# A change to a kernel

A Trainium2 kernel in raw Bass. Each change is traced through the code before it is run; then its result is given, and at the end why.

## The inputs

The reference program's inputs, by name, type and shape:

~~~text
x: float32 [3125, 64]
src: int32 [100000]
dst: int32 [100000]
edge_type_100: int32 [100000]
L0_gnn_W1: float32 [64, 64]
L0_gnn_b1: float32 [64]
L0_gnn_g1: float32 [64]
L0_gnn_be1: float32 [64]
L0_gnn_rm1: float32 [64]
L0_gnn_rv1: float32 [64]
L0_gnn_W2: float32 [64, 64]
L0_gnn_b2: float32 [64]
L0_gnn_g2: float32 [64]
L0_gnn_be2: float32 [64]
L0_gnn_rm2: float32 [64]
L0_gnn_rv2: float32 [64]
L1_gnn_W1: float32 [128, 128]
L1_gnn_b1: float32 [128]
L1_gnn_W2: float32 [128, 64]
L1_gnn_b2: float32 [64]
L2_gnn_init_rel: float32 [100, 64]
L2_gnn_c1_w_in: float32 [64, 128]
L2_gnn_c1_w_out: float32 [64, 128]
L2_gnn_c1_w_loop: float32 [64, 128]
L2_gnn_c1_w_rel: float32 [64, 128]
L2_gnn_c1_loop_rel: float32 [1, 64]
L2_gnn_c1_bias: float32 [128]
L2_gnn_c1_gamma: float32 [128]
L2_gnn_c1_beta: float32 [128]
L2_gnn_c2_w_in: float32 [128, 64]
L2_gnn_c2_w_out: float32 [128, 64]
L2_gnn_c2_w_loop: float32 [128, 64]
L2_gnn_c2_w_rel: float32 [128, 64]
L2_gnn_c2_loop_rel: float32 [1, 128]
L2_gnn_c2_bias: float32 [64]
L2_gnn_c2_gamma: float32 [64]
L2_gnn_c2_beta: float32 [64]
L3_gnn_W: float32 [64, 64]
L3_gnn_b: float32 [64]
L3_gnn_gamma: float32 [64]
L3_gnn_beta: float32 [64]
~~~

## The kernel

This version passes the check below. Parts that the changes do not touch are left out, as marked.

~~~python
from contextlib import ExitStack
import numpy as np
import concourse.bass as bass
from concourse import mybir
F32 = mybir.dt.float32
BF16 = mybir.dt.bfloat16
I32 = mybir.dt.int32
I16 = mybir.dt.int16
U16 = mybir.dt.uint16
ALU = mybir.AluOpType
ACT = mybir.ActivationFunctionType
AX = mybir.AxisListType
P = 128
NODES = 3125
BLOCKS = 25
LO = NODES // BLOCKS
# ... lines 17 to 20 left out
COLS = 2 * HC
LAST = HALF - (P - 1) * HC
UNUSED = P * HC - HALF
BUCKETS = 2 * BLOCKS
HT = 392
TILES = 2 * HT
GROUP = 4
GROUPS = TILES // GROUP
HS = 416
SPANS = 2 * HS
SPAN_GROUPS = SPANS // GROUP
KEPT = 64
SLOTS = HT * P
BANK = 512
BANKS = -(-NODES // BANK)
RELS = 100
# ... lines 37 to 42 left out
NQ = 2 * QUADS
# ... lines 44 to 46 left out
WIN = 20
WC = WIN * BLOCKS
NW = -(-NODES // WIN)
PITCH = NW * WIN
EIGHT = 8
PAIRS = 2 * NQ
DST_RING = 8
SRC_RING = 6
BANKS_USED = 7
AT_ONCE = 28
# ... lines 57 to 60 left out
CHUNKS = -(-NODES // CHUNK)
SEEN = NW * NQ
BLOCKS5 = 5
EVEN = LO // 16 * 16
ROWS = (slice(0, EVEN), slice(EVEN, LO))
# ... lines 66 to 72 stand in the diff
    im0 = im.copy()
    im[:, 0] = np.cos(np.pi * np.arange(d))
    fwd = np.concatenate([re, im], 1)
    neg = -re
    neg[:, 0] = im[:, 0]
    rel = np.concatenate([re, im0, neg], 1)
# ... lines 79 to 82 left out
def constants():
# ... lines 84 to 95 left out
    for d in (64, 128):
        fwd, rel, inv = dft(d)
# ... lines 98 to 101 left out
        self.sem = ctx.enter_context(nc.semaphore(name))
        self.base = 0
class Chain:
    def __init__(self, eng, signal):
        self.eng, self.of, self.n, self.turn = eng, signal, signal.base, 0
    def __call__(self, ins):
        self.n += 1
        ins.then_inc(self.of.sem, 1)
        self.eng.wait_ge(self.of.sem, self.n + self.turn)
    def looped(self, count, per):
        self.turn = 0
        self.n += (count - 1) * per
    def close(self):
        self.of.base = self.n
def gnn_stack(nc, a, out):
    ctx = ExitStack()
    with ctx:
        used = {}
        def sb(name, shape, dt, c=ctx):
            used[name] = used.get(name, 0) + 1
            if used[name] > 1:
                name = f"{name}_{used[name]}"
            return c.enter_context(nc.sbuf_tensor(name, shape, dt))
        def signal(name):
            return Signal(ctx, nc, name)
        psum = ctx.enter_context(nc.psum_tensor("psum", [P, 8 * BANK], F32))
        load = signal("load")
        store = signal("store")
        vec = signal("vec")
# ... lines 131 to 177 left out
        ident, before = cst[:, 0:P], cst[:, P:2 * P]
# ... lines 179 to 193 left out
        dinv_half = sb("dinv_half", [LO, BLOCKS, 2], F32)
# ... lines 195 to 197 left out
        row_i = sb("row_i", [P, COLS], I32, records)
# ... lines 199 to 214 left out
        with sort:
# ... lines 216 to 228 left out
            base = sb("base", [P, 2, BLOCKS], F32, sort)
# ... lines 230 to 259 left out
            with together() as block:
                @block.sync
                def _(sp):
                    sp.dma_start(cst[:], a["const_small"]).then_inc(load.sem, 16)
                    n = 1
                    for t, name in ((src_i, "src"), (dst_i, "dst"), (typ_i, "edge_type_100")):
                        for h in range(2):
# ... lines 267 to 269 left out
                            for rows in (slice(0, EVEN), slice(EVEN, P - 1)):
                                sp.dma_start(t[rows, h * HC:(h + 1) * HC], full[rows, :]).then_inc(load.sem, 16)
                            sp.dma_start(t[P - 1:P, h * HC:h * HC + LAST], rest).then_inc(load.sem, 16)
                            n += 3
                    for t, name in ((nat_src_i, "src"), (nat_dst_i, "dst")):
                        for h in range(2):
# ... lines 276 to 278 left out
                            for rows in (slice(0, QUADS - 2), slice(QUADS - 2, QUADS - 1)):
                                sp.dma_start(t[rows, h, :], full[rows, :]).then_inc(load.sem, 16)
                            sp.dma_start(t[QUADS - 1:QUADS, h, 0:QLAST], rest).then_inc(load.sem, 16)
# ... lines 282 to 290 left out
            with together() as block:
                @block.vector
                def _(dve):
# ... lines 294 to 315 left out
                    def bases(h):
                        bank = (6 + h) * BANK
# ... lines 318 to 384 left out
                def _(pe):
                    for h in range(2):
                        bank = (6 + h) * BANK
# ... lines 388 to 392 left out
                    for i, of in enumerate((n_lo, n_key, n_blk)):
                        for h in range(2):
                            for c in range(QUAD):
                                turn = nc.tensor.transpose(
# ... lines 397 to 469 left out
        with ExitStack() as t2:
# ... lines 471 to 477 left out
            src_made, src_squared, dst_made, blk_made, counted, added = (
# ... lines 479 to 778 left out
        with ExitStack() as t1:
            QUARTER = P // 4
            ones_b = sb("ones_b", [P, QUARTER], BF16, t1)
            share = sb("share", [P, 1], F32, t1)
# ... lines 783 to 786 left out
            with together() as block:
# ... lines 788 to 807 left out
                def _(pe):
                    wanted = pe.value_load(extra_i[0:1, 0:1], min_val=0, max_val=1)
                    pe.wait_ge(ones_made.sem, 2)
                    for bank in range(BANKS):
# ... lines 812 to 819 left out
                        with pe.If(wanted != 0):
                            with pe.Fori(0, BLOCKS) as s:
                                pe.wait_ge(sums_left_in.sem, s * 16 + (16 + 16 * bank * BLOCKS))
                                pe.sem_inc(passed.sem)
                                nc.tensor.matmul(psum[0:QUARTER, at], ones_b[0:LO, :], left[:, 0:w], start=False, stop=False,
                                                 skip_group_check=True).then_inc(sums_left_used.sem, 1)
# ... lines 826 to 847 left out
        def chunk(c):
            w = min(CHUNK, NODES - c * CHUNK)
            return c * CHUNK, w, range(c * CHUNK // LO, (c * CHUNK + w) // LO)
# ... lines 851 to 864 left out
        def dense(adj, parts12, parts3, ident_b, left, room, own, hidden, weights, post, act_post=None, save=None, read=None,
                  turned=False, begin=None):
            BANKS_IN = 2 if hidden else 4
# ... lines 868 to 872 left out
            with together() as block:
# ... lines 874 to 891 left out
                def _(pe):
                    wanted = pe.value_load(extra_i[0:1, 0:1], min_val=0, max_val=1)
                    def summed(c):
                        first, w, blocks = chunk(c)
                        to = (c % BANKS_IN) * BANK
# ... lines 897 to 900 left out
                        def third(s, at, rhs, half, stop=False):
                            half = slice(half * D, (half + 1) * D)
                            return nc.tensor.matmul(psum[half, at], parts3[:, s, :], rhs, start=False, stop=stop,
                                                    skip_group_check=True)
# ... lines 905 to 939 left out
                    def middle(c):
# ... lines 941 to 1028 left out
        def load_all(pairs):
            with together() as block:
                @block.sync
                def _(sp):
                    for dst, src in pairs:
                        sp.dma_start(dst, src).then_inc(load.sem, 16)
                    sp.wait_ge(load.sem, load.base + 16 * len(pairs))
            load.base += 16 * len(pairs)
        def row(name, n):
# ... lines 1038 to 1054 left out
        def over_blocks(v, n, m):
            return v.rearrange("p (b a) -> p b a", a=1).to_broadcast([LO, n, m])
# ... lines 1057 to 1078 left out
        with ExitStack() as c:
# ... lines 1080 to 1109 left out
            def keep_adjacency(sp, chunks):
                for k in chunks:
                    first, w_, _ = chunk(k)
                    for rows in ROWS:
                        sp.dma_start(saved_chunk(k)[rows, :].rearrange("p (s n) -> p s n", s=BLOCKS),
                                     adj_by_node[rows, :, first:first + w_]).then_inc(kept_adj.sem, 16)
# ... lines 1116 to 1151 left out
        with ExitStack() as c:
# ... lines 1153 to 1169 left out
            with together() as block:
                @block.sync
                def _(sp):
                    for dst, src in weights_in:
                        sp.dma_start(dst, src).then_inc(load.sem, 16)
                    sp.wait_ge(load.sem, load.base + 16 * len(weights_in))
# ... lines 1176 to 1187 left out
                def _(act):
                    act.wait_ge(lowered.sem, lowered.base + 1)
                    nc.scalar.activation(half_root[:], dinv_half[:], ACT.Sqrt).then_inc(act_step.sem, 1)
# ... lines 1191 to 1203 left out
        dense_room.close()
# ... lines 1205 to 1208 left out
        adj_stack.close()
        records.close()
        RING, DEEP = 8, 16
        gathered = [signal(f"gathered{u}") for u in range(DEEP)]
# ... lines 1213 to 1221 stand in the diff
            lead = (HS - HT) // GROUP
            past_half = g - GROUPS // 2
            if past_half < 0:
                return range(g, g + 1)
            if past_half < lead:
                return range(g + past_half, g + past_half + 2)
            return range(g + lead, g + lead + 1) if g < GROUPS - 1 else range(g + lead, SPAN_GROUPS)
        def begin_gathers(d, gx):
            block = Stage(running[0])
            @block.gpsimd
# ... lines 1232 to 1254 stand in the diff
                prod = middle_f32[:, ends:ends + KEPT * d]
# ... lines 1256 to 1265 stand in the diff
                        for g in range(SPAN_GROUPS):
                            if g >= OH_S:
                                act.wait_ge(group_done.sem, g - OH_S + 1 + group_done.base)
                            if g >= 1:
                                act.wait_ge(oh_s_made.sem, g + oh_s_made.base)
                            for k in range(GROUP):
                                t = g * GROUP + k
                                sq = nc.scalar.activation(sq_s[:, k, :], iota[:, 0:LO], ACT.Square,
                                                          bias=lo_s[:, t:t + 1], scale=-1.0)
                            sq.then_inc(squared.sem, 1)
                            act.wait_ge(squared.sem, g + 1 + squared.base)
                            nc.scalar.activation(oh_s[g % OH_S][:], sq_s[:], ACT.Relu, bias=one_col,
                                                 scale=-2.0).then_inc(oh_s_made.sem, 1)
                    @block.sync
                    def _(sp):
                        for g in range(GROUPS):
                            if g >= RING:
                                sp.wait_ge(oh_t_made.sem, g - RING + 1 + oh_t_made.base)
                            sp.dma_start(tb[g % RING][:], types[:, g * GROUP * P:(g + 1) * GROUP * P].to_broadcast([P, GROUP * P])
                                         ).then_inc(typed[g % RING].sem, 16)
                            if g == DEEP and beside is not None:
# ... lines 1287 to 1379 stand in the diff
                typed[u].base += 16 * len(range(u, GROUPS, RING))
        def small_products(jobs):
            with together() as block:
                @block.tensor
                def _(pe):
                    for j, (to, lhs, rhs, turned_, first) in enumerate(jobs):
                        k, m = to.shape
# ... lines 1387 to 1403 left out
        def make_tables(n, d, feat, fwd, make_feat):
            with ExitStack() as c3:
                sc = [sb(f"scaled{n}_{hf}", [LO, BLOCKS, d], F32, c3) for hf in range(2)]
# ... lines 1407 to 1410 left out
                with together() as block:
# ... lines 1412 to 1448 left out
                    def _(act):
# ... lines 1450 to 1454 left out
                        if n == 1:
                            for at in range(2 * NCH):
                                act.wait_ge(typed_in.sem, at + 1)
                                nc.scalar.copy(typ_t[:, at, :], psum[0:CH, at * BANK:at * BANK + P]).then_inc(typed_out.sem, 1)
                    @block.vector
                    def _(dve):
                        v = nc.vector
                        for c in range(CHUNKS):
# ... lines 1463 to 1465 left out
                            for hf in range(2):
                                v.tensor_tensor(sc[hf][:, at, :],
                                                psum[0:LO, (4 + c % 4) * BANK:(4 + c % 4) * BANK + len(blocks) * d].rearrange("p (b f) -> p b f", f=d),
                                                over_blocks(dinv_half[:, at, hf], len(blocks), d), ALU.mult).then_inc(scaled.sem, 1)
# ... lines 1470 to 1477 left out
                    def _(sp):
                        for c in range(CHUNKS):
                            first, w, blocks = chunk(c)
                            at = slice(blocks[0], blocks[-1] + 1)
                            for hf in range(2):
                                sp.wait_ge(scaled.sem, 2 * c + hf + 1 + scaled.base)
                                for rows in ROWS:
                                    sp.dma_start(table_d[d][hf * NODES + first:hf * NODES + first + w, :].rearrange("(b p) f -> p b f", p=LO)[rows, :, :],
                                                 sc[hf][rows, at, :]).then_inc(store.sem, 16)
                        if n == 1:
                            for half in range(2):
                                sp.wait_ge(typed_out.sem, (half + 1) * NCH)
                                sp.dma_start(typ_d[half * HT:(half + 1) * HT, :].rearrange("(c t) p -> t c p", t=CH),
                                             typ_t[:, half * NCH:(half + 1) * NCH, :]).then_inc(store.sem, 16)
                        sp.wait_ge(store.sem, store.base + 64 * CHUNKS + (32 if n == 1 else 0))
            for s in (feat_made, spectra_made):
# ... lines 1494 to 1501 stand in the diff
                first = sb("span_first", [P, 2, B1], F32, c)
                last = sb("span_last", [P, 2, BLOCKS], F32, c)
                both = sb("span_both", [P, 2, 2, B1], F32, c)
                diag = sb("span_diag", [B1, 4, B1], F32, c)
                cols = sb("span_cols", [B1, 4], F32, c)
                reached = sb("span_reached", [B1, 2, HS], BF16, c)
                steps = sb("span_steps", [B1, 2, P], BF16, c)
                ones = sb("span_ones", [B1, P], BF16, c)
                tile_of = sb("span_tile", [P, 2, HS], F32, c)
                less = sb("span_less", [P, 2, HS], F32, c)
                select = sb("span_select", [CH, 2 * NCH, HS], F32, c)
                src_t = sb("span_src_t", [CH, 2 * NCH, P], F32, c)
                row = sb("span_row", [1, 2, HS], F32, c)
                row_i = sb("span_row_i", [1, 2, HS], I32, c)
                src_turned, src_kept, spans_reached, spans_counted, selects_made, spans_read = (
                    signal(n) for n in ("src_turned", "src_kept", "spans_reached", "spans_counted", "selects_made", "spans_read"))
                with together() as block:
# ... lines 1519 to 1546 left out
                    def _(dve):
# ... lines 1548 to 1575 left out
                        for h in range(2):
                            link(v.tensor_tensor(tile_of[:, h, :], span_no[:], psum[:, h * BANK:h * BANK + HS], ALU.subtract))
                            for c_ in range(NCH):
                                link(v.tensor_scalar(select[:, h * NCH + c_, :], tile_of[0:CH, h, :], float(-CH * c_), part[0:CH, :],
                                                     ALU.add, ALU.is_equal))
                            dve.sem_inc(selects_made.sem, 1)
                        for h in range(2):
# ... lines 1583 to 1593 stand in the diff
                                                 less[:, h, :], ALU.add))
                        link.close()
        loop_done, loop_out = signal("loop_done"), signal("loop_out")
        end_scaled, end_turned, end_copied, end_done, end_out, counted = (
            signal(n) for n in ("end_scaled", "end_turned", "end_copied", "end_done", "end_out", "chunk_counted"))
        def comp_layer(c, n, d, m, feat, fwd, rel_in, y_t, norm, rel_next, make_feat, middle_f32, also=[], loaded=None,
                       beside=None, after=None):
            half, W, T = d // 2, 3 * d // 2, 2 * d // P
# ... lines 1602 to 1604 left out
            loop_t = sb(f"loop_term{n}", [m, NODES], F32, c)
            rel_parts = sb(f"rel_parts{n}", [P, 3, W], BF16, c)
            GE = GROUP * d
            gx = [middle_f32[:, u * GE:(u + 1) * GE].rearrange("p (g f) -> p g f", g=GROUP) for u in range(DEEP)]
            make_tables(n, d, feat, fwd, make_feat)
            begin_gathers(d, gx)
            with ExitStack() as c2:
# ... lines 1612 to 1621 left out
                turn = sb(f"loop_turn{n}", [d, d], F32, c2)
# ... lines 1623 to 1649 left out
                with together() as block:
# ... lines 1651 to 1664 left out
                    def _(act):
                        for k in range(CHUNKS):
                            first, w, _ = chunk(k)
                            act.wait_ge(loop_done.sem, k + 1 + loop_done.base)
                            nc.scalar.activation(loop_t[:, first:first + w], psum[0:m, k % 4 * BANK:k % 4 * BANK + w],
# ... lines 1670 to 1680 stand in the diff
                root = sb(f"end_root{n}", [m, 1], F32, c2)
                if after is not None:
                    running[0].sync(after)
                with together() as block:
# ... lines 1685 to 1706 stand in the diff
                        link(v.tensor_scalar(mean_var[:, 1:2], mean_var[:, 1:2], EPS, None, ALU.add))
                        dve.sem_inc(lowered.sem, 1)
                        dve.wait_ge(act_step.sem, act_step.base + 1)
# ... lines 1710 to 1712 left out
                        link(v.tensor_tensor(norm[:, 1:2], norm[:, 1:2], cols[:, 2:3], ALU.add))
                        link.close()
                    @block.tensor
# ... lines 1716 to 1729 stand in the diff
                                w = chunk(k - 1)[1]
# ... lines 1731 to 1737 stand in the diff
                                mm.then_inc(end_done.sem, 1)
                    @block.scalar
                    def _(act):
                        for k in range(CHUNKS):
                            w = chunk(k)[1]
# ... lines 1743 to 1751 stand in the diff
                    s.base += CHUNKS
                act_step.base += 1
                lowered.base += 1
        MIDDLE = 3
        CE = BLOCKS * CHUNK
        read = [signal(f"adj_again_in{c}") for c in range(CHUNKS)]
        with ExitStack() as c:
# ... lines 1759 to 1761 left out
            middle_f32 = adj_middle[:].bitcast(F32)
# ... lines 1763 to 1765 left out
            def bring(sp, c):
                for rows in ROWS:
                    sp.dma_start(again[c][rows, :], saved_chunk(c)[rows, :]).then_inc(read[c].sem, 16)
# ... lines 1769 to 1776 left out
            tables = ExitStack()
            rel = sb("rel", [RELS, D], F32, tables)
            rel2 = sb("rel2", [RELS, 2 * D], F32, tables)
# ... lines 1780 to 1787 stand in the diff
                span_no = sb("span_no", [P, HS], F32, c2)
                def turned_nodes(first, w, turned):
# ... lines 1790 to 1796 stand in the diff
                                                bias=norm1[:, 1:2], scale=norm1[:, 0:1])
                comp_layer(c2, 2, 2 * D, D, y1_t, fwd2[:], rel2[:], y2_t, norm2, None, bent, middle_f32,
                           beside=lambda sp: bring(sp, 0), after=lambda sp: [bring(sp, 1 + k) for k in range(MIDDLE)])
            tables.close()
# ... lines 1801 to 1803 left out
            for k in range(1 + MIDDLE, CHUNKS):
                first, w, _ = chunk(k)
# ... lines 1806 to 1890 left out
            stats = sb("l3_stats", [D, CHUNKS, 6], F32, summing)
# ... lines 1892 to 1896 left out
            y_t = first_f32[0:D, 0:NODES]
# ... lines 1898 to 1901 left out
            with together() as block:
# ... lines 1903 to 1910 left out
                def _(act):
                    for k in range(CHUNKS):
                        first, w_, _ = chunk(k)
                        act.wait_ge(spread.sem, k + 1)
                        nc.scalar.copy(scale_in[:, first:first + w_], psum[0:D, k * BANK:k * BANK + w_]).then_inc(spread_out.sem, 1)
# ... lines 1916 to 2043 left out
~~~

## The check

Each version is built for the chip and then run in the instruction-level simulator with its race detector on. The run must end, and the outputs must be finite and agree with the reference within bounds. A version can fail by a data race, a semaphore race, a deadlock, NaN or inf, wrong values, a read of memory that it has not written, or a refusal by the build. The simulator fills memory that was never written with NaN and refuses most reads of bytes that still belong to an earlier tile.

## Change 1, to the kernel above

~~~diff
--- before.py
+++ after.py
@@ -66,7 +66,7 @@
 assert HT % GROUP == 0 and HT % CH == 0 and NQ % STEP == 0 and PAIRS % AT_ONCE == 0 and PAIRS % BATCH == 0 and QE // 2 < QLAST <= QE
 assert P < NW <= 2 * P and WC <= BANK
 assert HALF <= HT * P and -(-HALF // P) + BLOCKS <= HS and 0 < LAST <= HC and HS % GROUP == 0
-assert SPANS - TILES <= KEPT - 3 * GROUP and (HS - HT) % GROUP == 0 and HT % GROUP == 0
+assert HS % 16 == 0 and SPANS - TILES <= KEPT - 3 * GROUP and (HS - HT) % GROUP == 0 and HT % GROUP == 0
 def dft(d):
     n = np.arange(d)[:, None] * np.arange(d // 2)[None, :] * (2 * np.pi / d)
     re, im = np.cos(n), -np.sin(n)
@@ -1213,9 +1213,10 @@
         typed = [signal(f"typed{u}") for u in range(RING)]
         oh_t_made, oh_s_made = signal("oh_t_made"), signal("oh_s_made")
         rel_done, mult_done, prod_done = signal("rel_done"), signal("mult_done"), signal("prod_done")
-        group_done, squared, sums_added = signal("group_done"), signal("squared"), signal("sums_added")
+        group_done, squared = signal("group_done"), signal("squared")
+        nothing_made, half_kept = signal("nothing_made"), signal("half_kept")
         AHEAD = 3
-        BEHIND = 3
+        TRAIL = 8
         MANY = 4
         OH_S = 8
         def spans_with(g):
@@ -1232,23 +1233,26 @@
             def _(pool):
                 for g in range(GROUPS):
                     if g >= DEEP:
-                        pool.wait_ge(mult_done.sem, g - DEEP + 1 + mult_done.base)
+                        pool.wait_ge(mult_done.sem, 4 * (g - DEEP + 1) + mult_done.base)
                     for k in range(GROUP):
                         t = g * GROUP + k
                         nc.gpsimd.indirect_dma_start(
                             gx[g % DEEP][:, k, :], None, table_d[d],
                             bass.IndirectOffsetOnAxis(ap=gidx_s[:, t:t + 1], axis=0),
                         ).then_inc(gathered[g % DEEP].sem, 16)
-        def edge_pass(d, acc, rel_parts, gx, middle_f32, beside):
+        def edge_pass(d, first_half, rel_parts, gx, middle_f32, beside):
             W = 3 * d // 2
             RS = 2 * d
-            RB = GROUP * RS
-            RELS_KEPT = 4 * BANK // RB
-            early = min(AHEAD, RELS_KEPT)
+            SUB = BANK // RS
+            SUBS = GROUP // SUB
+            split_pass = first_half is not None
+            HALF_SPANS = SPAN_GROUPS // 2
+            middle = next(g for g in range(GROUPS) if HALF_SPANS in spans_with(g))
             with ExitStack() as c:
                 tb = [sb(f"tb{u}", [P, GROUP * P], BF16, c) for u in range(RING)]
                 oh_t = [sb(f"oh_t{u}", [P, GROUP * P], BF16, c) for u in range(AHEAD + 1)]
                 oh_s = [sb(f"oh_s{u}", [P, GROUP, LO], F32, c) for u in range(OH_S)]
+                nothing = sb("nothing", [P, BANK], BF16, c)
                 ends = DEEP * GROUP * d
                 part_prod = middle_f32[:, ends:ends + 2 * GROUP * d].rearrange("p (g s f) -> p g s f", g=GROUP, s=2)
                 ends += 2 * GROUP * d
@@ -1256,10 +1260,8 @@
                 ends += KEPT * d
                 sq_s = middle_f32[:, ends:ends + GROUP * LO].rearrange("p (g l) -> p g l", g=GROUP)
                 by_tile = prod[:].rearrange("p (t f) -> p t f", f=d)
-                ps_rel = [psum[:, u * RB:(u + 1) * RB] for u in range(RELS_KEPT)]
-                ps_out = [psum[0:LO, (4 + u) * BANK:(4 + u) * BANK + GROUP * d] for u in range(BEHIND + 1)]
+                ps_rel = psum[:, 7 * BANK:8 * BANK]
                 types = typ_d.rearrange("(a t) p -> a (t p)", a=1)
-                acc2 = acc.rearrange("p k f -> p (k f)")
                 with together() as block:
                     @block.scalar
                     def _(act):
@@ -1287,93 +1289,106 @@
                                 beside(sp)
                     @block.vector
                     def _(dve):
-                        link = Chain(dve, vec)
                         v = nc.vector
                         def type_one_hot(g):
                             dve.wait_ge(typed[g % RING].sem, 16 * (g // RING + 1) + typed[g % RING].base)
                             v.tensor_scalar(oh_t[g % (AHEAD + 1)][:], tb[g % RING][:], part, None,
                                             ALU.is_equal).then_inc(oh_t_made.sem, 1)
-                        regs = [dve.alloc_register(f"bucket{d}_{k}") for k in range(MANY * GROUP)]
-                        def load_buckets(first):
-                            dve.load(regs, bucket_r[0:1, first:first + MANY * GROUP])
-                            return [dve.snap(r, min_val=0, max_val=BUCKETS - 1) for r in regs]
-                        def add_group(g, buckets):
-                            dve.wait_ge(group_done.sem, g + 1 + group_done.base)
-                            for k in range(GROUP):
-                                to = acc2[:, bass.ds(buckets[g % MANY * GROUP + k] * d, d)]
-                                link(v.tensor_tensor(to, to, ps_out[g % (BEHIND + 1)][:, k * d:(k + 1) * d], ALU.add))
-                            dve.sem_inc(sums_added.sem, 1)
-                        link(v.memset(acc, 0.0))
+                        def products(g, u):
+                            rows = gx[g % DEEP][:, u * SUB:(u + 1) * SUB, :]
+                            rel = ps_rel.rearrange("p (g w) -> p g w", w=RS)
+                            for s in range(2):
+                                mul = v.tensor_tensor(
+                                    part_prod[:, u * SUB:(u + 1) * SUB, s, :].rearrange("p g (a f) -> p g a f", a=2),
+                                    rows[:, :, s * d // 2:(s + 1) * d // 2].rearrange("p g (a f) -> p g a f", a=1).to_broadcast([P, SUB, 2, d // 2]),
+                                    rel[:, :, s * d // 2:s * d // 2 + d].rearrange("p g (a f) -> p g a f", a=2),
+                                    ALU.mult)
+                            return mul
+                        v.memset(nothing[:], 0.0).then_inc(nothing_made.sem, 1)
                         for g in range(AHEAD):
                             type_one_hot(g)
-                        for g in range(GROUPS + BEHIND):
-                            if g < GROUPS:
-                                if g < early:
-                                    dve.wait_ge(rel_done.sem, 1 + rel_done.base)
-                                else:
-                                    dve.wait_ge(group_done.sem, spans_with(g - early).stop + group_done.base)
-                                dve.wait_ge(gathered[g % DEEP].sem, 16 * GROUP * (g // DEEP + 1) + gathered[g % DEEP].base)
-                                if g >= 1:
-                                    dve.wait_ge(prod_done.sem, g + prod_done.base)
-                                rel = ps_rel[g % RELS_KEPT].rearrange("p (g w) -> p g w", w=RS)
-                                for s in range(2):
-                                    mul = v.tensor_tensor(
-                                        part_prod[:, :, s, :].rearrange("p g (a f) -> p g a f", a=2),
-                                        gx[g % DEEP][:, :, s * d // 2:(s + 1) * d // 2].rearrange("p g (a f) -> p g a f", a=1).to_broadcast([P, GROUP, 2, d // 2]),
-                                        rel[:, :, s * d // 2:s * d // 2 + d].rearrange("p g (a f) -> p g a f", a=2),
-                                        ALU.mult)
-                                mul.then_inc(mult_done.sem, 1)
-                                if g + AHEAD < GROUPS:
+                        for g in range(GROUPS):
+                            if g >= TRAIL:
+                                dve.wait_ge(group_done.sem, spans_with(g - TRAIL).stop + group_done.base)
+                            dve.wait_ge(gathered[g % DEEP].sem, 16 * GROUP * (g // DEEP + 1) + gathered[g % DEEP].base)
+                            if g >= 1:
+                                dve.wait_ge(prod_done.sem, g + prod_done.base)
+                            for u in range(SUBS):
+                                dve.wait_ge(rel_done.sem, g * SUBS + u + 1 + rel_done.base)
+                                products(g, u).then_inc(mult_done.sem, 4 // SUBS)
+                                if u == 0 and g + AHEAD < GROUPS:
                                     type_one_hot(g + AHEAD)
-                                dve.wait_ge(mult_done.sem, g + 1 + mult_done.base)
-                                at = g * GROUP % KEPT
-                                v.tensor_tensor(by_tile[:, at:at + GROUP, :], part_prod[:, :, 0, :], part_prod[:, :, 1, :],
-                                                ALU.add).then_inc(prod_done.sem, 1)
-                            if g >= BEHIND:
-                                for j in spans_with(g - BEHIND):
-                                    if j % MANY == 0:
-                                        buckets = load_buckets(j * GROUP)
-                                    add_group(j, buckets)
-                        link.close()
+                            dve.wait_ge(mult_done.sem, 4 * (g + 1) + mult_done.base)
+                            at = g * GROUP % KEPT
+                            v.tensor_tensor(by_tile[:, at:at + GROUP, :], part_prod[:, :, 0, :], part_prod[:, :, 1, :],
+                                            ALU.add).then_inc(prod_done.sem, 1)
+                            if split_pass and g == middle:
+                                dve.wait_ge(group_done.sem, HALF_SPANS + group_done.base)
+                                v.tensor_tensor(first_half, psum[0:LO, 0:BLOCKS * d].rearrange("p (b f) -> p b f", f=d),
+                                                over_blocks(dinv_half[:, :, 0], BLOCKS, d), ALU.mult).then_inc(half_kept.sem, 1)
                     @block.tensor
                     def _(pe):
-                        def relations(g):
-                            pe.wait_ge(oh_t_made.sem, g + 1 + oh_t_made.base)
-                            if g >= RELS_KEPT:
-                                pe.wait_ge(mult_done.sem, g - RELS_KEPT + 1 + mult_done.base)
-                            for k in range(GROUP):
+                        def clear():
+                            for bank in range(BANKS_USED):
+                                nc.tensor.matmul(psum[0:LO, bank * BANK:(bank + 1) * BANK], nothing[:, 0:LO], nothing[:],
+                                                 start=True, stop=False, skip_group_check=True)
+                        def relations(i):
+                            g, u = i // SUBS, i % SUBS
+                            if u == 0:
+                                pe.wait_ge(oh_t_made.sem, g + 1 + oh_t_made.base)
+                            if i >= 1:
+                                pe.wait_ge(mult_done.sem, i * (4 // SUBS) + mult_done.base)
+                            for k in range(SUB):
                                 for s in range(3):
-                                    mm = nc.tensor.matmul(ps_rel[g % RELS_KEPT][:, k * RS:k * RS + W],
-                                                          oh_t[g % (AHEAD + 1)][:, k * P:(k + 1) * P],
+                                    mm = nc.tensor.matmul(ps_rel[:, k * RS:k * RS + W],
+                                                          oh_t[g % (AHEAD + 1)][:, (u * SUB + k) * P:(u * SUB + k + 1) * P],
                                                           rel_parts[:, s, :], start=(s == 0), stop=(s == 2))
-                            return mm
-                        for g in range(early):
-                            mm = relations(g)
-                        mm.then_inc(rel_done.sem, 1)
-                        regs = [[pe.alloc_register(f"tile{d}_{u}_{k}") for k in range(MANY * GROUP)] for u in range(2)]
-                        def load_tiles(g):
-                            of = regs[g // MANY % 2]
-                            pe.load(of, tile_r[0:1, g * GROUP:(g + MANY) * GROUP])
-                            return [pe.snap(r, min_val=0, max_val=KEPT - 1) for r in of]
+                            mm.then_inc(rel_done.sem, 1)
+                        regs = [pe.alloc_register(f"span{d}_{k}") for k in range(2 * MANY * GROUP)]
+                        def load_spans(j):
+                            for k in range(2):
+                                pe.load(regs[k * MANY * GROUP:(k + 1) * MANY * GROUP],
+                                        span_r[0:1, (2 * (j // MANY) + k) * MANY * GROUP:(2 * (j // MANY) + k + 1) * MANY * GROUP])
+                            low, high = (0, BUCKETS - 1) if not split_pass else (0, BLOCKS - 1) if j < HALF_SPANS else (BLOCKS, BUCKETS - 1)
+                            return ([pe.snap(r, min_val=0, max_val=KEPT - 1) for r in regs[0:MANY * GROUP]],
+                                    [pe.snap(r, min_val=low, max_val=high) for r in regs[MANY * GROUP:]])
+                        pe.wait_ge(nothing_made.sem, 1 + nothing_made.base)
+                        clear()
+                        for i in range(SUBS):
+                            relations(i)
+                        tiles, buckets = load_spans(0)
                         for g in range(GROUPS):
-                            if g + early < GROUPS:
-                                relations(g + early)
-                            pe.wait_ge(prod_done.sem, g + 1 + prod_done.base)
-                            for j in spans_with(g):
-                                if j % MANY == 0:
-                                    tiles = load_tiles(j)
-                                pe.wait_ge(oh_s_made.sem, j + 1 + oh_s_made.base)
-                                if j > BEHIND:
-                                    pe.wait_ge(sums_added.sem, j - BEHIND + sums_added.base)
-                                for k in range(GROUP):
-                                    mm = nc.tensor.matmul(ps_out[j % (BEHIND + 1)][:, k * d:(k + 1) * d], oh_s[j % OH_S][:, k, :],
-                                                          prod[:, bass.ds(tiles[j % MANY * GROUP + k] * d, d)], start=True, stop=True)
-                                mm.then_inc(group_done.sem, 1)
-            for s in (mult_done, oh_t_made, prod_done):
+                            products_of = [(j, k) for j in spans_with(g) for k in range(GROUP)]
+                            share = -(-len(products_of) // SUBS)
+                            for u in range(SUBS):
+                                if g + 1 < GROUPS:
+                                    relations((g + 1) * SUBS + u)
+                                if u == 0:
+                                    if split_pass and g == middle:
+                                        pe.wait_ge(half_kept.sem, 1 + half_kept.base)
+                                        clear()
+                                    pe.wait_ge(prod_done.sem, g + 1 + prod_done.base)
+                                for j, k in products_of[u * share:(u + 1) * share]:
+                                    if k == 0:
+                                        pe.wait_ge(oh_s_made.sem, j + 1 + oh_s_made.base)
+                                    less = BLOCKS if split_pass and j >= HALF_SPANS else 0
+                                    n = j % MANY * GROUP + k
+                                    mm = nc.tensor.matmul(psum[0:LO, bass.ds((buckets[n] - less) * d, d)], oh_s[j % OH_S][:, k, :],
+                                                          prod[:, bass.ds(tiles[n] * d, d)], start=False, stop=False,
+                                                          skip_group_check=True)
+                                    if k == GROUP - 1:
+                                        mm.then_inc(group_done.sem, 1)
+                                    if n == MANY * GROUP - 1 and j + 1 < SPAN_GROUPS:
+                                        tiles, buckets = load_spans(j + 1)
+            mult_done.base += 4 * GROUPS
+            rel_done.base += SUBS * GROUPS
+            for s in (oh_t_made, prod_done):
                 s.base += GROUPS
-            for s in (oh_s_made, squared, group_done, sums_added):
+            for s in (oh_s_made, squared, group_done):
                 s.base += SPAN_GROUPS
-            rel_done.base += 1
+            nothing_made.base += 1
+            if split_pass:
+                half_kept.base += 1
             for u in range(DEEP):
                 gathered[u].base += 16 * GROUP * len(range(u, GROUPS, DEEP))
             for u in range(RING):
@@ -1494,8 +1509,11 @@
                 s.base += CHUNKS
             scaled.base += 2 * CHUNKS
             store.base += 64 * CHUNKS + (32 if n == 1 else 0)
-        def make_spans(src_s, span_no, lo_s, bucket_r, tile_r):
+        def make_spans(src_s, span_no, lo_s, span_r):
             B1 = BLOCKS + 1
+            SETS = HS // (MANY * GROUP)
+            def spans_of(h, kind):
+                return span_r[:].rearrange("p (n k s) -> p n k s", k=2, s=MANY * GROUP)[:, h * SETS:(h + 1) * SETS, kind, :]
             with ExitStack() as c:
                 after = sb("span_after", [P, 2, B1], F32, c)
                 as_int = sb("span_as_int", [P, 2, B1], I32, c)
@@ -1583,11 +1601,13 @@
                             reaches = psum[:, (2 + h) * BANK:(2 + h) * BANK + HS]
                             link(v.tensor_scalar(less[:, h, :], reaches, float(-LO), float(LO), ALU.mult, ALU.add))
                             link(v.tensor_scalar(row[:, h, :], reaches[0:1, :], -1.0, float(BLOCKS - 1), ALU.add, ALU.min))
-                            link(v.tensor_scalar(bucket_r[:, h * HS:(h + 1) * HS], row[:, h, :], float(h * BLOCKS), None, ALU.add))
+                            link(v.tensor_scalar(spans_of(h, 1), row[:, h, :].rearrange("p (n s) -> p n s", s=MANY * GROUP),
+                                                 float(h * BLOCKS), None, ALU.add))
                             link(v.tensor_scalar(row[:, h, :], tile_of[0:1, h, :], float(h * HT), float(TILES - 1), ALU.add, ALU.min))
                         link(v.tensor_copy(row_i[:], row[:]))
                         link(v.tensor_scalar(row_i[:], row_i[:], KEPT - 1, None, ALU.bitwise_and))
-                        link(v.tensor_copy(tile_r[:].rearrange("p (h t) -> p h t", h=2), row_i[:]))
+                        for h in range(2):
+                            link(v.tensor_copy(spans_of(h, 0), row_i[:, h, :].rearrange("p (n s) -> p n s", s=MANY * GROUP)))
                         for h in range(2):
                             dve.wait_ge(spans_read.sem, h + 1)
                             link(v.tensor_tensor(lo_s[:, h * HS:(h + 1) * HS], psum[:, (4 + h) * BANK:(4 + h) * BANK + HS],
@@ -1670,11 +1690,16 @@
                                                  ACT.Identity, bias=cols[:, 0:1], scale=1.0 / 3.0).then_inc(loop_out.sem, 1)
                 for s in (loop_done, loop_out):
                     s.base += CHUNKS
-            acc = sb(f"acc{n}", [LO, BUCKETS, d], F32, c)
-            edge_pass(d, acc[:], rel_parts, gx, middle_f32, beside)
-            by_block = acc[:].rearrange("p (h b) f -> p b h f", h=2)
+            summed = sb(f"summed{n}", [LO, BLOCKS, 2, d] if T == 1 else [LO, 2, BLOCKS, d], F32, c)
+            edge_pass(d, None if T == 1 else summed[:, 0, :, :], rel_parts, gx, middle_f32, beside)
             with ExitStack() as c2:
-                sc = sb(f"end_scaled{n}", [LO, 2, 4, 2, d], F32, c2)
+                LEAD = CHUNKS if T == 1 else 4
+                turned_to = [[7, 1], [0, 2]] if T == 1 else [[7, 0], [1, 2]]
+                product_to = [1, 4] if T == 1 else [3, 4]
+                def scales_for(k):
+                    return min(CHUNKS, k + 1) if k >= 2 else [1, 2 if T == 1 else 3][k]
+                def scales_for_product(k):
+                    return min(CHUNKS, CHUNKS if T == 1 else 4 + k)
                 turn = sb(f"end_turned{n}", [P, 2, T, CHUNK], F32, c2)
                 stats = sb(f"end_stats{n}", [m, CHUNKS, 6], F32, c2)
                 mean_var = sb(f"end_mean{n}", [m, 2], F32, c2)
@@ -1685,22 +1710,27 @@
                     @block.vector
                     def _(dve):
                         v = nc.vector
-                        for k in range(CHUNKS + 2):
+                        for k in range(CHUNKS + LEAD):
                             if k < CHUNKS:
                                 blocks = chunk(k)[2]
                                 at, nb = slice(blocks[0], blocks[-1] + 1), len(blocks)
-                                if k >= 2:
-                                    dve.wait_ge(end_turned.sem, k - 1 + end_turned.base)
-                                v.tensor_tensor(sc[:, k % 2, 0:nb, :, :], by_block[:, at, :, :],
-                                                dinv_half[:, at, :].rearrange("p b (h a) -> p b h a", a=1).to_broadcast([LO, nb, 2, d]),
-                                                ALU.mult).then_inc(end_scaled.sem, 1)
-                            if k >= 2:
-                                first, w, _ = chunk(k - 2)
-                                dve.wait_ge(end_done.sem, k - 1 + end_done.base)
-                                v.scalar_tensor_tensor(y_t[:, first:first + w], psum[0:m, (4 + k % 2) * BANK:(4 + k % 2) * BANK + w], 1.0 / 3.0,
-                                                       loop_t[:, first:first + w], ALU.mult, ALU.add).then_inc(end_out.sem, 1)
-                                dve.wait_ge(end_out.sem, k - 1 + end_out.base)
-                                v.bn_stats(stats[:, k - 2, :], y_t[:, first:first + w]).then_inc(counted.sem, 1)
+                                if T == 1:
+                                    v.tensor_tensor(summed[:, at, :, :],
+                                                    psum[0:LO, 0:BUCKETS * d].rearrange("p (h b f) -> p b h f", h=2, f=d)[:, at, :, :],
+                                                    dinv_half[:, at, :].rearrange("p b (h a) -> p b h a", a=1).to_broadcast([LO, nb, 2, d]),
+                                                    ALU.mult).then_inc(end_scaled.sem, 1)
+                                else:
+                                    v.tensor_tensor(summed[:, 1, at, :],
+                                                    psum[0:LO, 0:BLOCKS * d].rearrange("p (b f) -> p b f", f=d)[:, at, :],
+                                                    over_blocks(dinv_half[:, at, 1], nb, d), ALU.mult).then_inc(end_scaled.sem, 1)
+                            if k >= LEAD:
+                                n_ = k - LEAD
+                                first, w, _ = chunk(n_)
+                                dve.wait_ge(end_done.sem, n_ + 1 + end_done.base)
+                                v.scalar_tensor_tensor(y_t[:, first:first + w], psum[0:m, product_to[n_ % 2] * BANK:product_to[n_ % 2] * BANK + w],
+                                                       1.0 / 3.0, loop_t[:, first:first + w], ALU.mult, ALU.add).then_inc(end_out.sem, 1)
+                                dve.wait_ge(end_out.sem, n_ + 1 + end_out.base)
+                                v.bn_stats(stats[:, n_, :], y_t[:, first:first + w]).then_inc(counted.sem, 1)
                         dve.wait_ge(counted.sem, CHUNKS + counted.base)
                         link = Chain(dve, vec)
                         link(v.bn_aggr(mean_var[:], stats[:].rearrange("p k s -> p (k s)")))
@@ -1716,14 +1746,14 @@
                     def _(pe):
                         for k in range(CHUNKS + 1):
                             if k < CHUNKS:
-                                pe.wait_ge(end_scaled.sem, k + 1 + end_scaled.base)
+                                pe.wait_ge(end_scaled.sem, scales_for(k) + end_scaled.base)
                                 if k >= 2:
                                     pe.wait_ge(end_copied.sem, k - 1 + end_copied.base)
-                                for j in range(len(chunk(k)[2])):
+                                for j, b in enumerate(chunk(k)[2]):
                                     for t in range(T):
-                                        to = (k % 2 * T + t) * BANK + j * LO
+                                        to = turned_to[k % 2][t] * BANK + j * LO
                                         mm = nc.tensor.transpose(psum[:, to:to + LO],
-                                                                 sc[:, k % 2, j, :, :].rearrange("p h f -> p (h f)") if T == 1 else sc[:, k % 2, j, t, :],
+                                                                 summed[:, b, :, :].rearrange("p h f -> p (h f)") if T == 1 else summed[:, t, b, :],
                                                                  ident[0:LO, 0:LO])
                                 mm.then_inc(end_turned.sem, 1)
                             if k >= 1:
@@ -1731,7 +1761,8 @@
                                 pe.wait_ge(end_copied.sem, k + end_copied.base)
                                 if k >= 3:
                                     pe.wait_ge(end_out.sem, k - 2 + end_out.base)
-                                at = (4 + (k - 1) % 2) * BANK
+                                pe.wait_ge(end_scaled.sem, scales_for_product(k - 1) + end_scaled.base)
+                                at = product_to[(k - 1) % 2] * BANK
                                 for t in range(T):
                                     mm = nc.tensor.matmul(psum[0:m, at:at + w], wp[:, t, :], turn[:, (k - 1) % 2, t, 0:w],
                                                           start=(t == 0), stop=(t == T - 1))
@@ -1743,9 +1774,10 @@
                             act.wait_ge(end_turned.sem, k + 1 + end_turned.base)
                             if k >= 2:
                                 act.wait_ge(end_done.sem, k - 1 + end_done.base)
-                            nc.scalar.copy(turn[:, k % 2, :, 0:w],
-                                           psum[:, k % 2 * T * BANK:(k % 2 + 1) * T * BANK].rearrange("p (t w) -> p t w", t=T)[:, :, 0:w]
-                                           ).then_inc(end_copied.sem, 1)
+                            for t in range(T):
+                                at = turned_to[k % 2][t] * BANK
+                                copied = nc.scalar.copy(turn[:, k % 2, t, 0:w], psum[:, at:at + w])
+                            copied.then_inc(end_copied.sem, 1)
                         act.wait_ge(lowered.sem, lowered.base + 1)
                         nc.scalar.activation(root[:], mean_var[:, 1:2], ACT.Sqrt).then_inc(act_step.sem, 1)
                 for s in (end_scaled, end_turned, end_copied, end_done, end_out, counted):
@@ -1780,8 +1812,7 @@
             fwd2 = sb("fwd2", [2 * D, 2 * D], F32, tables)
             lo_s = sb("lo_s", [P, SPANS], F32, tables)
             gidx_s = sb("gidx_s", [P, TILES + 2 * GROUP], I32, tables)
-            bucket_r = sb("bucket_r", [1, SPANS], I32, tables)
-            tile_r = sb("tile_r", [1, SPANS], I32, tables)
+            span_r = sb("span_r", [1, 2 * SPANS], I32, tables)
             with ExitStack() as c2:
                 x_t = sb("x_turned", [D, NODES], F32, c2)
                 src_s = sb("src_s", [P, TILES], F32, c2)
@@ -1790,7 +1821,7 @@
                     return nc.scalar.copy(x_t[:, first:first + w], turned)
                 comp_layer(c2, 1, D, 2 * D, x_t[:], fwd1[:], rel[:], y1_t, norm1, rel2[:], turned_nodes, middle_f32,
                            [(rel[:], a["L2_gnn_init_rel"]), (fwd2[:], a["const_dft128"][:, 0:2 * D]),
-                            (span_no[:], a["const_spans"])], lambda: make_spans(src_s, span_no, lo_s, bucket_r, tile_r))
+                            (span_no[:], a["const_spans"])], lambda: make_spans(src_s, span_no, lo_s, span_r))
             with ExitStack() as c2:
                 def bent(first, w, _):
                     return nc.scalar.activation(y1_t[:, first:first + w], y1_t[:, first:first + w], ACT.Tanh,
~~~

### Trace

1. The hunks in order.
 - Asserts: adds `HS % 16 == 0`.
 - Signals: drops `sums_added` and `BEHIND`; adds `nothing_made`, `half_kept` and `TRAIL = 8`.
 - Gathers: the wait becomes `4 * (g - DEEP + 1)` on `mult_done`.
 - `edge_pass` head: `SUB`, `SUBS`, `middle` and the `nothing` buffer; `ps_rel` becomes bank 7 alone.
 - `edge_pass` body: the DVE no longer adds; PE accumulates in banks 0 to 6 at register offsets; `clear()` and a middle flush are added; bases change.
 - `make_spans`: `bucket_r` and `tile_r` merge into `span_r`, in sets of 16.
 - End: `acc` becomes `summed`; DVE scales straight from PSUM; banks move by `turned_to` and `product_to`; `LEAD` and `scales_for` are added; ACT copies per `t`.
 - Allocation: `span_r` of 2*SPANS, and the call with it.

2. Sizes. HT=392, TILES=784, GROUPS=196, HS=416, SPANS=832, SPAN_GROUPS=208, HALF_SPANS=104, and 416 is 26*16. Layer 1 has d=64: RS=128, SUB=4, SUBS=1, 50*64=3200 columns. Layer 2 has d=128: RS=256, SUB=2, SUBS=2, 25*128=3200 columns. Both end at column 3200, inside bank 6; bank 7 starts at 3584. Slices of 64 or 128 at multiples of themselves never cross a 512 boundary.

3. Accumulation bits. `clear()` runs `start=True` over each of 7 banks with M=125 and 512 zero columns, so all columns are zero with bits set in all four quadrants. The Trainium skill's PSUM page says a matmul without `first_mm` then adds, and that a `first_mm` clears only its own bank. The `start=(s == 0)` matmuls are in bank 7 only. The sums survive. `nothing` is memset before `pe.wait_ge(nothing_made.sem, 1 + nothing_made.base)`.

4. `mult_done` counts. With SUBS=1 each group adds 4; with SUBS=2 each half adds 2. `relations(i)` waits i*(4//SUBS), all products of sub i-1. The gather at g=16 waits 4, the products of group 0, which are the readers of `gx[0]`. The add waits 4*(g+1). Bases grow by 784 and SUBS*196, matching. Is an increment of 4 legal on a compute instruction? The skill's overview says compute semaphores increment by 1; the printed lines show no other compute increment above 1. This stays a risk of a refusal, though the count itself is consistent.

5. First trips, SUBS=2. PE clears, runs `relations(0)`, and `relations(1)` waits for `mult_done` 2. DVE has made three one-hots, waits `rel_done` 1, multiplies and gives 2. PE gives `rel_done` 2, DVE gives 4. PE step 0: `relations(2)` waits 4, met; then `prod_done` 1, met; then `relations(3)` waits 6, which is products(1,0), needing `rel_done` 3, already given. No cycle. Bank 7 is never read and written together, because every rewrite waits for the products.

6. `oh_t` has 4 slots. `type_one_hot(g + 3)` overwrites slot (g-1)%4 after `rel_done` g*SUBS+1, which in PE program order follows every relation of g-1. Closed.

7. Is `TRAIL = 8` too long for 64 kept tiles (16 groups)? Span group j runs at j=g up to 97, two per step for g=98..103, then j=g+6, and 201..207 at g=195. A span's tile trails its span number by at most about 25, so step g' reads groups from g'-7. DVE writing group g destroys group g-16, last read at step g-9. The wait `spans_with(g - TRAIL).stop` covers step g-8. One step of margin remains.

8. Middle. `spans_with(101)` is 104..105 (98 gives 98,99; 99 gives 100,101; 100 gives 102,103), so `middle` is 101. DVE at 101 finishes both products and the add, then waits `group_done` 104. PE step 100 reaches that after `relations(203)`, which waits 4*101+2, products(101,0), issued earlier. PE step 101 writes bank 7, then waits `half_kept` before `clear()`. DVE's read of banks 0 to 6 therefore meets no PE write there, and no second-half span comes before the flush.

9. Registers. Set j//4 lies at offset 32*(j//4), tiles first, buckets at +16; `spans_of(h, kind)` with k=2, s=16 writes exactly that, half 1 from set 26. Reload follows n=15, the last use in program order. j=104 begins set 26, so the snap range 25..49 starts exactly there, and `less` is 25. For g=195 the 28 products split 14 and 14; both the `k == 0` wait and the n=15 reload travel with them. The last set is 51, columns 1632..1663 of 1664. `row` is clamped to 24 before h*25, so the ranges hold.

10. End, T=1. The old passing `sc` held 4 blocks per chunk, so CHUNK is taken as 500 and CHUNKS as 7. Chunk k reads 256k and 1600+256k. Bank 0 is read only by chunks 0 and 1; transpose 1 writes bank 0 after `scales_for(1)` = 2. Bank 7 is free. Products go to banks 1 and 4 after all 7 scalings, which DVE issues without any wait since LEAD=7. `rearrange("p (h b f) -> p b h f", h=2, f=d)` puts b on the sliced dimension, matching `summed`.

11. End, T=2. Chunk k reads bank k. Transposes 0 use 7 and 0 after 1 scaling; transposes 1 use 1 and 2 after 3; product 0 uses bank 3 after 4, product 1 bank 4 after 5. Does DVE block before scaling 5? At k=4 it scales first, then waits `end_done` 1, which needs only 4. Product 3 needs 7 scalings; DVE k=6 scales after `end_done` 2, product 1, already issued. Reuse of 3 and 4 waits `end_out` k-2, the reader of two products back. ACT increments `end_copied` on its last copy, and ScalarE is strict FIFO. No collision or cycle.

12. The removed adds took the DVE waits on the final `group_done` values with them: ACT waits up to 200, DVE up to the stop of step 187, which is 194. Nothing printed waits for 208 before the end stage reads PSUM. Ordering then rests on the end of the `together()` block, whose definition is left out. Printed code does not settle whether that end waits for completion.

13. Space. `summed` has the size of `acc`; `span_r` equals the two old rows. `nothing` adds 1024 bytes per partition during the pass; `sc` is gone later. The total cannot be formed.

14. Weighing. No ordering fault appears inside either stage. The riskiest new access is PE's accumulation into banks 0 to 6 against DVE's reads: `pe.wait_ge(half_kept.sem, 1 + half_kept.base)` closes the middle one, while the final one rests on the stage boundary. The increment of 4, the register-held PSUM output and the extra 1 KiB are smaller risks of a refusal. The forecast is a pass.

Verdict before the run: it passes the check (chance of passing: 72 in 100).

### Result

The version passed the check. It also gave the right result on a Trainium2 chip.

## Why change 1 passed

A near version failed with a data race:

~~~text
PsumBankConflict: PSUM bank conflict (core 0): DVE READ(psum) and the earlier PE WRITE(psum) both use PSUM bank 7, partitions 0-31, and nothing orders them: the earlier instruction is PE instruction #3203 and engine DVE is only synchronized with PE instructions through #3197.
Prior Instruction I-27806 :  PE Matmult out=[dt.float32@psum_set+3968:[[4096, 128], [1, 96]]] in=[dt.bfloat16@rel_parts1_set+192:[[288, 128], [1, 96]], dt.bfloat16@oh_t0_set+384:[[512, 128], [1, 128]]] start_tensor_calc=False stop_tensor_calc=True tile_size=(128, 128) tile_position=(0, 0)  update:S[rel_done]++1
[cut]
~~~

From that version to this one (the hunks that bear on the fault; 4 others are left out):

~~~diff
--- before.py
+++ after.py
@@ -1244,5 +1244,5 @@
             W = 3 * d // 2
             RS = 2 * d
-            SUB = BANK // 2 // RS
+            SUB = BANK // RS
             SUBS = GROUP // SUB
             split_pass = first_half is not None
@@ -1261,5 +1261,5 @@
                 sq_s = middle_f32[:, ends:ends + GROUP * LO].rearrange("p (g l) -> p g l", g=GROUP)
                 by_tile = prod[:].rearrange("p (t f) -> p t f", f=d)
-                ps_rel = [psum[:, 7 * BANK + u * SUB * RS:7 * BANK + (u + 1) * SUB * RS] for u in range(2)]
+                ps_rel = psum[:, 7 * BANK:8 * BANK]
                 types = typ_d.rearrange("(a t) p -> a (t p)", a=1)
                 with together() as block:
@@ -1345,9 +1337,9 @@
                             if u == 0:
                                 pe.wait_ge(oh_t_made.sem, g + 1 + oh_t_made.base)
-                            if i >= 2:
-                                pe.wait_ge(mult_done.sem, (i - 1) * (4 // SUBS) + mult_done.base)
+                            if i >= 1:
+                                pe.wait_ge(mult_done.sem, i * (4 // SUBS) + mult_done.base)
                             for k in range(SUB):
                                 for s in range(3):
-                                    mm = nc.tensor.matmul(ps_rel[i % 2][:, k * RS:k * RS + W],
+                                    mm = nc.tensor.matmul(ps_rel[:, k * RS:k * RS + W],
                                                           oh_t[g % (AHEAD + 1)][:, (u * SUB + k) * P:(u * SUB + k + 1) * P],
                                                           rel_parts[:, s, :], start=(s == 0), stop=(s == 2))
@@ -1363,25 +1355,30 @@
                         pe.wait_ge(nothing_made.sem, 1 + nothing_made.base)
                         clear()
-                        for i in range(2):
+                        for i in range(SUBS):
                             relations(i)
                         tiles, buckets = load_spans(0)
                         for g in range(GROUPS):
-                            for i in range(g * SUBS + 2, min((g + 1) * SUBS + 2, SUBS * GROUPS)):
-                                relations(i)
-                            if split_pass and g == middle:
-                                pe.wait_ge(half_kept.sem, 1 + half_kept.base)
-                                clear()
-                            pe.wait_ge(prod_done.sem, g + 1 + prod_done.base)
-                            for j in spans_with(g):
-                                pe.wait_ge(oh_s_made.sem, j + 1 + oh_s_made.base)
-                                less = BLOCKS if split_pass and j >= HALF_SPANS else 0
-                                for k in range(GROUP):
+                            products_of = [(j, k) for j in spans_with(g) for k in range(GROUP)]
+                            share = -(-len(products_of) // SUBS)
+                            for u in range(SUBS):
+                                if g + 1 < GROUPS:
+                                    relations((g + 1) * SUBS + u)
+                                if u == 0:
+                                    if split_pass and g == middle:
+                                        pe.wait_ge(half_kept.sem, 1 + half_kept.base)
+                                        clear()
+                                    pe.wait_ge(prod_done.sem, g + 1 + prod_done.base)
+                                for j, k in products_of[u * share:(u + 1) * share]:
+                                    if k == 0:
+                                        pe.wait_ge(oh_s_made.sem, j + 1 + oh_s_made.base)
+                                    less = BLOCKS if split_pass and j >= HALF_SPANS else 0
                                     n = j % MANY * GROUP + k
                                     mm = nc.tensor.matmul(psum[0:LO, bass.ds((buckets[n] - less) * d, d)], oh_s[j % OH_S][:, k, :],
                                                           prod[:, bass.ds(tiles[n] * d, d)], start=False, stop=False,
                                                           skip_group_check=True)
-                                mm.then_inc(group_done.sem, 1)
-                                if j % MANY == MANY - 1 and j + 1 < SPAN_GROUPS:
-                                    tiles, buckets = load_spans(j + 1)
+                                    if k == GROUP - 1:
+                                        mm.then_inc(group_done.sem, 1)
+                                    if n == MANY * GROUP - 1 and j + 1 < SPAN_GROUPS:
+                                        tiles, buckets = load_spans(j + 1)
             mult_done.base += 4 * GROUPS
             rel_done.base += SUBS * GROUPS
~~~

The easiest place to break is bank 7. PE writes the relation products there and DVE reads them, while banks 0 to 6 hold the running sums. `if i >= 1:` with `pe.wait_ge(mult_done.sem, i * (4 // SUBS) + mult_done.base)` makes every rewrite wait until products i-1 are done. `dve.wait_ge(rel_done.sem, g * SUBS + u + 1 + rel_done.base)` holds the read until the writes end.

The near version split the bank into two halves and waited only for `(i - 1) * (4 // SUBS)`, so PE could fill one half while DVE read the other. Its message fits. For `rel_parts1`, RS is 128 and SUB was 2. Column 3968 is 3584 + 256 + 128, so it is the second product of the upper half, in its third term (`stop_tensor_calc=True`). The DVE read is likely of the lower half; the message does not give its columns.

The rule comes from the message and from the Trainium skill's PSUM page: two engines must be kept apart by bank and quadrant, since disjoint columns do not help.

The sums survive the pass because each `start=True` in `edge_pass` outside `clear()` lies in bank 7. At the middle, `half_kept` holds the second `clear()` behind DVE's read.

The trace in hindsight. The forecast was right. Step 5 decided it, with step 4's counts: bank 7 is rewritten only after its products. Steps 3, 8, 10 and 11 close the sums, the flush and the end banks.



Step 10 took CHUNK as 500 from the shape of `sc`, and step 12 left the end of `together()` open because its definition is left out. The pass settles, for the build and simulator, the increment of 4, the register-held PSUM output, the added 1024 bytes and that stage boundary. The right result on the chip agrees, though one correct result does not by itself prove the ordering.

To carry over. When a change moves a matmul result that another engine reads into one PSUM bank, or splits that bank in halves, check that each rewrite waits for the reader's last access to the whole bank on those quadrants, not only to its own columns. Check too that no `start=True` falls in a bank and quadrant that hold running sums still to be added to.
